# A change to a kernel

A Trainium2 kernel in raw Bass for eight cores. Each change is traced through the code before it is run; then its result is given, and at the end why.

## The inputs

From the reference program:

~~~python
kernel_name = 'mk_adaln_d1_jaxref_1024_f83685'
def setup_inputs(seed: int = 0):
    np.random.seed(seed)
    _w = jnp.asarray
    def _L0_attn_setup():
        import jax, jax.numpy as jnp
        import numpy as np
        B, S, D_IN = (4, 2048, 1024)
        D_Q = D_K = D_V = 1024
        key = jax.random.key(seed)
        ks = jax.random.split(key, 6)
        s = lambda d: 1.0 / np.sqrt(d)
        return {'x': jax.random.normal(ks[0], (B, S, D_IN), dtype=jnp.float32), 'Wk': jax.random.normal(ks[1], (D_K, D_IN), dtype=jnp.float32) * s(D_IN), 'Wq': jax.random.normal(ks[2], (D_Q, D_IN), dtype=jnp.float32) * s(D_IN), 'Wv': jax.random.normal(ks[3], (D_V, D_IN), dtype=jnp.float32) * s(D_IN), 'Wa': jax.random.normal(ks[4], (D_Q, D_K), dtype=jnp.float32) * s(D_K), 'Wb': jax.random.normal(ks[5], (D_V, D_V), dtype=jnp.float32) * s(D_V)}
    _L0_attn_in = _L0_attn_setup()
    def _L0_ffn_setup():
        import jax, jax.numpy as jnp
        import numpy as np
        BITS = 8
        LORA_RANK = 16
        LORA_ALPHA = 32
        SCALING = LORA_ALPHA / LORA_RANK
        def fake_quant_weight(w, bits=BITS):
            qmax = 2.0 ** (bits - 1) - 1
            scale = jnp.max(jnp.abs(w)) / qmax
            wq = jnp.clip(jnp.round(w / scale), -qmax - 1, qmax) * scale
            return w + jax.lax.stop_gradient(wq - w)
        def qat_lora_linear(x, W, b, A, B):
            Wq = fake_quant_weight(W)
            base = jnp.einsum('bsi,oi->bso', x, Wq) + b
            lora = jnp.einsum('bsr,or->bso', jnp.einsum('bsi,ri->bsr', x, A), B)
            return base + SCALING * lora
        key = jax.random.key(seed)
        ks = jax.random.split(key, 9)
        d, f = (1024, 4096)
        s_in = 1.0 / np.sqrt(d)
        s_ff = 1.0 / np.sqrt(f)
        return {'hidden_states': jax.random.normal(ks[0], (4, 2048, d), jnp.float32), 'W_fc': jax.random.normal(ks[1], (f, d), jnp.float32) * s_in, 'b_fc': jnp.zeros((f,), jnp.float32), 'A_fc': jax.random.normal(ks[2], (LORA_RANK, d), jnp.float32) * s_in, 'B_fc': jnp.zeros((f, LORA_RANK), jnp.float32), 'W_proj': jax.random.normal(ks[3], (d, f), jnp.float32) * s_ff, 'b_proj': jnp.zeros((d,), jnp.float32), 'A_proj': jax.random.normal(ks[4], (LORA_RANK, f), jnp.float32) * s_ff, 'B_proj': jnp.zeros((d, LORA_RANK), jnp.float32)}
    _L0_ffn_in = _L0_ffn_setup()
    _L0_c = _w((lambda *s: np.random.randn(*s).astype(np.float32) * 0.05)(4, 1024))
    _L0_wmod = _w((lambda *s: np.random.randn(*s).astype(np.float32) * 0.05)(1024, 6 * 1024) * (1024 ** -0.5))
    _d = {
        "L0_attn_x": _L0_attn_in["x"],
        "L0_attn_Wk": _L0_attn_in["Wk"],
        "L0_attn_Wq": _L0_attn_in["Wq"],
        "L0_attn_Wv": _L0_attn_in["Wv"],
        "L0_attn_Wa": _L0_attn_in["Wa"],
        "L0_attn_Wb": _L0_attn_in["Wb"],
        "L0_ffn_W_fc": _L0_ffn_in["W_fc"],
        "L0_ffn_b_fc": _L0_ffn_in["b_fc"],
        "L0_ffn_A_fc": _L0_ffn_in["A_fc"],
        "L0_ffn_B_fc": _L0_ffn_in["B_fc"],
        "L0_ffn_W_proj": _L0_ffn_in["W_proj"],
        "L0_ffn_b_proj": _L0_ffn_in["b_proj"],
        "L0_ffn_A_proj": _L0_ffn_in["A_proj"],
        "L0_ffn_B_proj": _L0_ffn_in["B_proj"],
        "L0_c": _L0_c,
        "L0_wmod": _L0_wmod,
    }
    _x0 = _d["L0_attn_x"]
    _d["L0_attn_x"] = jax.random.normal(jax.random.fold_in(jax.random.key(seed), 1), (4, 4096, 1024), dtype=_x0.dtype)
    del _x0
    return _d
~~~

## The kernel

This version passes the check below. Parts that the changes do not touch are left out, as marked.

~~~python
import numpy as np
import ml_dtypes
import concourse.bass as bass
import concourse.mybir as mybir
from concourse.bass_utils import run_bass_kernel_spmd
from concourse.alu_op_type import AluOpType as OP
from contextlib import ExitStack
F32 = mybir.dt.float32
BF16 = mybir.dt.bfloat16
AF = mybir.ActivationFunctionType
AX = mybir.AxisListType
S, OWN, D, FF, R = 4096, 2048, 1024, 4096, 16
NCH = 8
NQT = 16
NKT = 32
MAGIC = 12582912.0
SEG = ("sa", "ca", "ga", "sb", "cb", "gb")
SEG_COL = {"sa": 0, "ca": 1, "ga": 2, "sb": 3, "cb": 4, "gb": 5}
MACS = [8, 0, 8, 8, 8] + [0] * 11
AMAX_A = [0, 0, 3, 3, 3, 4, 4, 4, 4] + [0] * 7
AMAX_B = [0, 0, 2, 2, 2, 9, 8, 8, 8] + [0] * 7
QUANT_A = [0] * 10 + [2, 2, 2, 2, 2, 2]
QUANT_B = [0] * 9 + [6, 8, 8, 8, 8, 8, 6]
I_FIN = 9
NQO = 6
LOADS = []
FREED = []
SLOT = []
RING0 = (0, 1, 2, 3, 10, 11, 12, 13, 4, 5, 6, 7)
RING1 = (4, 5, 6, 7, 0, 1, 2, 3)
def _stage(kind, k, sem, count, slot):
    LOADS.append((kind, k))
    FREED.append((sem, count))
    SLOT.append(slot)
def _wm(k, slot):
    _stage("wm", k, "mac", k + 1, slot)
def _x(k, slot):
    _stage("x", k, "xnp" if k % 2 else "xn", k // 2 + 1, slot)
for _c in range(8):
    _stage("wa", _c, "wa", _c + 1, RING0[len(LOADS) % 12])
    _stage("wq", _c, "wq", _c + 1, RING0[len(LOADS) % 12])
for _c in range(8):
    _stage("wk", _c, "wk", _c + 1, RING0[len(LOADS) % 12])
for _k in range(4):
    _x(_k, RING0[len(LOADS) % 12])
for _k in range(16):
    _wm(_k, RING0[len(LOADS) % 12])
    if _k % 4 == 3:
        _x(4 + _k // 4, RING0[len(LOADS) % 12])
for _k in range(8, 32):
    _x(_k, RING1[len(LOADS) % 8])
N_X = len(LOADS)
for _k in range(8):
    _wm(16 + _k, len(LOADS) % 4)
for _c in range(8):
    _stage("wb", _c, "wb", _c + 1, len(LOADS) % 4)
for _c in range(8):
    _stage("wv", _c, "wv", _c + 1, len(LOADS) % 4)
N_START = len(LOADS)
RING = (0, 1, 2, 3, 8, 9)
_n = {"wm": 24, "am": 0, "qz": 0}
def _fill(kind, count):
    for _ in range(count):
        k = _n[kind]
        sem = {"wm": "mac", "am": "amx", "qz": "qz2"}[kind]
        _stage(kind, k, sem, k + 1, RING[(len(LOADS) - N_START) % 6])
        _n[kind] = k + 1
N_IT = []
for _i in range(NQT):
    _fill("am", AMAX_A[_i])
    _fill("qz", QUANT_A[_i])
    if _i == I_FIN:
        for _k in range(4):
            _stage("lo", _k, "lora", _k + 1, RING[(len(LOADS) - N_START) % 6])
    if _i >= 2:
        _fill("wm", MACS[_i])
    _fill("am", AMAX_B[_i])
    _fill("qz", QUANT_B[_i])
    N_IT.append(len(LOADS))
PLACE = {what: n for n, what in enumerate(LOADS)}
BEFORE, USES = [], []
for _m in range(len(LOADS)):
    _same = [j for j in range(_m) if SLOT[j] == SLOT[_m]]
    BEFORE.append(_same[-1] if _same else None)
    USES.append(len(_same) + 1)
SEMS = (
    "ld0", "kset", "silu", "st0", "st1", "st2", "st3", "st4", "st5", "st6", "st7", "st8", "st9", "st10", "st11", "st12", "st13",
    "wa", "wq", "wk", "wv", "wb", "mac", "mpe", "mev", "gbst",
    "t2mm", "t2a", "mmm", "ma", "vmm", "vev",
    "bns", "lnv", "lstd", "rstd", "nmean", "xn", "xnp", "xtr", "kfe", "hown", "qmm", "qev",
    "qb0", "qb1", "qb2", "qb3", "ql0", "ql1",
    "sA", "sB", "mA", "nm", "expA", "expB", "corr", "resc", "linv",
    "trA", "trB", "tAe", "tBe", "pv", "ahv", "aht", "ahe", "op", "x1v", "ln2",
    "xr", "x1s0", "x1s1", "x1s2", "x1s3",
    "gmx", "amx", "amr", "amst", "amg", "fin", "lora", "qz1", "qz2",
    "qf0", "qf1", "qf2", "qf3", "qf4", "qf5", "qp0", "qp1", "qp2", "qp3", "qp4", "qp5",
    "std2", "rs2", "wf0", "wf1", "wf2", "wf3", "wf4", "wf5", "wf6", "wf7",
    "wp0", "wp1", "wp2", "wp3", "gbl", "gbs", "fx0", "fx1", "fxn", "ftr", "fh2",
    "l1mm", "l1e", "fc", "gelu", "l2mm", "l2e", "pj", "pjm", "rl0", "rl1", "radd",
    "outv", "outd0", "outd1",
)
def build():
    nc = bass.Bass("TRN2", target_bir_lowering=False, dynamic_dma_scratch_size=4096)
    def dram(name, shape, dt, kind):
        return nc.dram_tensor(name, shape, dt, kind=kind).ap()
    def din(name, shape, dt=F32):
        return dram(name, shape, dt, "ExternalInput")
    x_in = din("x_in", [S, D])
    ccol_in = din("ccol_in", [128, 8])
    wmod_in = din("wmod_in", [D, 6 * D])
    wk_in = din("wk_in", [D, D])
    wq_in = din("wq_in", [D, D])
    wv_in = din("wv_in", [8, 128, 1024])
    wa_in = din("wa_in", [D, D])
    wbT_in = din("wbT_in", [D, D])
    wfcT_in = din("wfcT_in", [D, FF])
    wpjT_in = din("wpjT_in", [FF, D])
    bfc_in = din("bfc_in", [128, 32])
    bpj_in = din("bpj_in", [1, D])
    lora_in = din("lora_in", [4, 128, 1024])
    idb_in = din("idb_in", [128, 128], BF16)
    out_hbm = dram("out", [OWN, D], F32, "ExternalOutput")
    x1_hbm = dram("x1_sc", [OWN, D], F32, "Internal")
    q_hbm = dram("q_sc", [NQT, 128, NCH, 128], BF16, "Internal")
    wfq_hbm = dram("wfq_sc", [D, FF], BF16, "Internal")
    wpq_hbm = dram("wpq_sc", [FF, D], BF16, "Internal")
    gb_hbm = dram("gb_sc", [1, D], F32, "Internal")
    am_hbm = dram("am_sc", [128, 2], F32, "Internal")
    es = ExitStack()
    def sb(name, cols, dt=F32):
        return es.enter_context(nc.sbuf_tensor(name, [128, cols], dt))
    KF = sb("KF", 32768, BF16)
    VT = sb("VT", 32768, BF16)
    R2 = sb("R2", 8192, BF16)
    R1 = sb("R1", 8192, BF16)
    R3 = sb("R3", 8192, BF16)
    ST = sb("ST", 4096)
    XR = sb("XR", 1024)
    MA = sb("MA", 2048)
    BC = sb("BC", 2304)
    QS = sb("QS", 2048, BF16)
    idb = sb("idb", 128, BF16)
    ones = sb("ones", 128)
    epsc = sb("epsc", 1)
    ccol = sb("ccol", 8)
    scol = sb("scol", 8)
    bfc = sb("bfc", 32)
    cols = {n: sb(n + "_col", 8) for n in ("sa", "ca", "sb", "cb")}
    bst = sb("bst", 24)
    mv = sb("mv", 64)
    std1 = sb("std1", 32)
    rstd1 = sb("rstd1", 32)
    nmr1 = sb("nmr1", 32)
    mv2 = sb("mv2", 32)
    std2 = sb("std2", 16)
    rstd2 = sb("rstd2", 16)
    mcol = sb("mcol", 16)
    lcol = sb("lcol", 16)
    amt = sb("amt", 64)
    amr = sb("amr", 2)
    amg = sb("amg", 2)
    inv = sb("inv", 2)
    inv2 = sb("inv2", 2)
    qsc = sb("qsc", 2)
    def stg(n):
        t = SLOT[n]
        if t < 4:
            return ST[:, t * 1024:(t + 1) * 1024]
        if t < 8:
            return R2[:, (t - 4) * 2048:(t - 3) * 2048].bitcast(F32)
        if t < 10:
            return R3[:, (t - 8) * 2048:(t - 7) * 2048].bitcast(F32)
        return VT[:, 8192 + (t - 10) * 2048:8192 + (t - 9) * 2048].bitcast(F32)
    wa_sb, wq_sb = VT[:, 16384:24576], VT[:, 24576:32768]
    wk_sb, t2_sb = KF[:, 16384:24576], KF[:, 24576:32768]
    wb_sb, wv_sb = R3[:], R1[:]
    m_sb, wvb = R1[:], R1[:]
    alphaA, alphaB, alphaT = R2[:, 0:2048], R2[:, 2048:4096], R2[:, 4096:8192]
    acc = [MA[:, 0:1024], MA[:, 1024:2048]]
    ga_bc = BC[:, 0:1024]
    amb = BC[:, 0:256]
    ah = BC[:, 1024:1536].bitcast(BF16)
    ahT = BC[:, 1536:2048].bitcast(BF16)
    qout = [MA[:, 0:512].bitcast(BF16), MA[:, 512:1024].bitcast(BF16)] + [
        R3[:, 4096 + j * 1024:4096 + (j + 1) * 1024] for j in range(4)]
    afc = BC[:, 0:512].bitcast(BF16)
    bfcB = BC[:, 512:1024].bitcast(BF16)
    apj = BC[:, 2048:2304].bitcast(BF16)
    bpjB = MA[:, 1024:1536].bitcast(BF16)
    l1 = MA[:, 1536:1792].bitcast(BF16)
    l2 = MA[:, 1792:2048].bitcast(BF16)
    hid_tiles = [R2, R1]
    gbs_bc, gbb_bc = ST[:, 2048:3072], ST[:, 3072:4096]
    res = [MA[:, 0:1024], XR[:]]
    tmp = BC[:, 1024:1536]
    def hid(oc):
        return hid_tiles[oc // 16][:, (oc % 16) * 512:(oc % 16 + 1) * 512]
    def q_bank(n):
        return n % 4 if n < 24 else 4 + n % 2
    def tokens_after(n):
        if n < 8:
            return 8 + n // 2 if n % 2 == 1 else None
        return n + 4 if n < 24 else None
    def qring(n):
        t = n % 8
        if t < 4:
            return BC[:, 1024 + t * 256:1024 + (t + 1) * 256].bitcast(BF16)
        return XR[:, (t - 4) * 256:(t - 3) * 256].bitcast(BF16)
    def h2(tb):
        return R3[:, (tb % 2) * 4096:(tb % 2 + 1) * 4096]
    def kf(half, ic, t0, n):
        o = half * 16384 + ic * 2048 + t0
        return KF[:, o:o + n]
    def kf_tile(kt):
        half, t0 = kt // 16, (kt % 16) * 128
        return KF[:, half * 16384:(half + 1) * 16384].rearrange(
            "p (i t) -> p i t", i=8)[:, :, t0:t0 + 128]
    PS = es.enter_context(nc.psum_tensor("PS", [128, 4096], F32))
    def bank(b):
        return PS[:, b * 512:(b + 1) * 512]
    def bankT(b):
        return PS[:, b * 512:(b + 1) * 512].bitcast(BF16)
    pE = PS[:, 0:2048]
    pO = PS[:, 2048:3072]
    BO, BTA, BTB = 4, 6, 7
    COL_BANK = {0: 4, 1: 5, 3: 7, 4: 7}
    sm = {n: es.enter_context(nc.semaphore("s_" + n)) for n in SEMS}
    def st_wait(e, n):
        e.wait_ge(sm["st%d" % SLOT[n]], 16 * USES[n])
    def seg_src(k):
        seg, kc = SEG[k // 8], k % 8
        c0 = SEG_COL[seg] * 1024
        return wmod_in[kc * 128:(kc + 1) * 128, c0:c0 + 1024]
    def w_src(k):
        if k < 32:
            ic, fq = k // 4, k % 4
            return wfcT_in[ic * 128:(ic + 1) * 128, fq * 1024:(fq + 1) * 1024]
        return wpjT_in[(k - 32) * 128:(k - 31) * 128, :]
    def w_dst(k):
        if k < 32:
            ic, fq = k // 4, k % 4
            return wfq_hbm[ic * 128:(ic + 1) * 128, fq * 1024:(fq + 1) * 1024]
        return wpq_hbm[(k - 32) * 128:(k - 31) * 128, :]
    def src_of(kind, k):
        if kind == "wm":
            return seg_src(k)
        if kind == "x":
            return x_in[k * 128:(k + 1) * 128, :]
        if kind in ("am", "qz"):
            return w_src(k)
        if kind == "lo":
            return lora_in[k]
        if kind == "wv":
            return wv_in[k]
        w = {"wa": wa_in, "wq": wq_in, "wk": wk_in, "wb": wbT_in}[kind]
        return w[k * 128:(k + 1) * 128, :]
    def qstore_sem(k):
        return "q%s%d" % ("f" if k < 32 else "p", k % NQO)
    def qstore_count(k):
        return sum(1 for j in range(0 if k < 32 else 32, k + 1) if j % NQO == k % NQO)
    def all_stored(e, ks):
        for j in range(NQO):
            e.wait_ge(sm[qstore_sem(max(k for k in ks if k % NQO == j))],
                      16 * qstore_count(max(k for k in ks if k % NQO == j)))
    with nc.Block() as blk:
        @blk.sync
        def _(e):
            e.dma_start(out=ccol[:], in_=ccol_in).then_inc(sm["ld0"], 16)
            e.dma_start(out=idb[:], in_=idb_in).then_inc(sm["ld0"], 16)
            e.dma_start(out=bfc[:], in_=bfc_in).then_inc(sm["ld0"], 16)
            def load(n):
                if BEFORE[n] is not None:
                    e.wait_ge(sm[FREED[BEFORE[n]][0]], FREED[BEFORE[n]][1])
                if SLOT[n] in (8, 9) and BEFORE[n] is None:
                    e.wait_ge(sm["vmm"], 16)
                e.dma_start(out=stg(n), in_=src_of(*LOADS[n])
                            ).then_inc(sm["st%d" % SLOT[n]], 16)
            n_q = PLACE[("x", 20)]
            for n in range(n_q):
                load(n)
            e.wait_ge(sm["qb0"], 16 * 8)
            for i in range(2):
                e.dma_start(out=QS[:, i * 1024:(i + 1) * 1024], in_=q_hbm[i]
                            ).then_inc(sm["ql%d" % i], 16)
            for n in range(n_q, N_START):
                load(n)
            n = N_START
            for i in range(NQT):
                if i >= 1 and i + 1 < NQT:
                    e.wait_ge(sm["sB"], i)
                    if (i + 1) % 4 == 0:
                        e.wait_ge(sm["qb%d" % ((i + 1) // 4)], 16 * 8)
                    p = (i + 1) % 2
                    e.dma_start(out=QS[:, p * 1024:(p + 1) * 1024], in_=q_hbm[i + 1]
                                ).then_inc(sm["ql%d" % p], 16)
                while n < N_IT[i]:
                    load(n)
                    n += 1
            all_stored(e, range(32))
            e.wait_ge(sm["sB"], NQT)
            e.wait_ge(sm["hown"], 4)
            wf3 = wfq_hbm.rearrange("(i p) f -> p i f", p=128)
            kf3 = KF[:].rearrange("p (i f) -> p i f", i=8)
            def wf_load(j):
                e.dma_start(out=kf3[:, :, j * 512:(j + 1) * 512],
                            in_=wf3[:, :, j * 512:(j + 1) * 512]).then_inc(sm["wf%d" % j], 16)
            def fx_load(kt):
                if kt >= 2:
                    e.wait_ge(sm["fxn"], kt - 1)
                e.dma_start(out=ST[:, (kt % 2) * 1024:(kt % 2 + 1) * 1024],
                            in_=x1_hbm[kt * 128:(kt + 1) * 128, :]
                            ).then_inc(sm["fx%d" % (kt % 2)], 16)
            wf_load(0)
            e.wait_ge(sm["qz2"], 64)
            e.wait_ge(sm["x1s0"], 64)
            fx_load(0)
            fx_load(1)
            wf_load(1)
            e.wait_ge(sm["gbst"], 16)
            e.dma_start(out=gbs_bc, in_=gb_hbm.to_broadcast([128, D])
                        ).then_inc(sm["gbl"], 16)
            e.dma_start(out=gbb_bc, in_=bpj_in.to_broadcast([128, D])).then_inc(sm["gbl"], 16)
            wf_load(2)
            fx_load(2)
            wf_load(3)
            fx_load(3)
            for j in range(4, 8):
                wf_load(j)
            all_stored(e, range(32, 64))
            e.wait_ge(sm["pv"], NQT)
            wp3 = wpq_hbm.rearrange("(h p) o -> p h o", p=128)
            vt3 = VT[:].rearrange("p (h o) -> p h o", h=32)
            for j in range(4):
                e.dma_start(out=vt3[:, j * 8:(j + 1) * 8, :], in_=wp3[:, j * 8:(j + 1) * 8, :]
                            ).then_inc(sm["wp%d" % j], 16)
            for tb in range(4):
                for tt in range(4):
                    kt = tb * 4 + tt
                    s = kt % 2
                    if kt >= 2:
                        e.wait_ge(sm["outd%d" % s], 16 * (kt // 2))
                    if kt == 1:
                        e.wait_ge(sm["x1s3"], 64)
                        e.wait_ge(sm["ln2"], 16)
                    e.dma_start(out=res[s], in_=x1_hbm[kt * 128:(kt + 1) * 128, :]
                                ).then_inc(sm["rl%d" % s], 16)
                    if tb < 3:
                        if tt == 0:
                            e.wait_ge(sm["x1s%d" % (tb + 1)], 64)
                        fx_load(kt + 4)
        @blk.gpsimd
        def _(e):
            e.memset(ones[:], 1.0)
            e.memset(epsc[:], 1e-5).then_inc(sm["kset"], 1)
            def cast(kind, c, dst):
                n = PLACE[(kind, c)]
                st_wait(e, n)
                e.tensor_copy(out=dst[:, c * 1024:(c + 1) * 1024], in_=stg(n)
                              ).then_inc(sm[kind], 1)
            for c in range(8):
                cast("wq", c, wq_sb)
            for c in range(8):
                cast("wk", c, wk_sb)
            e.wait_ge(sm["qmm"], 32)
            for c in range(8):
                cast("wb", c, wb_sb)
            for c in range(8):
                cast("wv", c, wv_sb)
            def quant_store(k):
                e.wait_ge(sm["qz2"], k + 1)
                e.dma_start(out=w_dst(k), in_=qout[k % NQO]).then_inc(sm[qstore_sem(k)], 16)
            qk = 0
            for i in range(NQT + 2):
                t = i - 2
                if i == 5:
                    e.wait_ge(sm["mev"], 6)
                    e.dma_start(out=gb_hbm, in_=ga_bc[0:1, :]).then_inc(sm["gbst"], 16)
                if t >= 0:
                    if t == 0:
                        for b in range(4):
                            e.wait_ge(sm["qb%d" % b], 16 * 8)
                    else:
                        e.wait_ge(sm["x1s%d" % ((t - 1) // 4)], 16 * ((t - 1) % 4 + 1))
                        e.wait_ge(sm["ln2"], t)
                    e.dma_start(out=XR[:], in_=x_in[t * 128:(t + 1) * 128, :]
                                ).then_inc(sm["xr"], 16)
                if i == I_FIN:
                    e.wait_ge(sm["amr"], 2)
                    e.dma_start(out=am_hbm, in_=amr[:]).then_inc(sm["amst"], 16)
                    e.wait_ge(sm["amst"], 16)
                    e.wait_ge(sm["gbst"], 16)
                    e.dma_start(out=amb, in_=am_hbm.rearrange("p m -> (p m)")[None, :]
                                .to_broadcast([128, 256])).then_inc(sm["amg"], 16)
                if t >= 0:
                    e.wait_ge(sm["x1v"], 2 * (t + 1))
                    e.dma_start(out=x1_hbm[t * 128:(t + 1) * 128, :], in_=XR[:]
                                ).then_inc(sm["x1s%d" % (t // 4)], 16)
                if i < NQT:
                    for _j in range(QUANT_A[i] + QUANT_B[i]):
                        quant_store(qk)
                        qk += 1
            e.wait_ge(sm["gbs"], 2)
            for kt in range(16):
                s = kt % 2
                e.wait_ge(sm["rl%d" % s], 16 * (kt // 2 + 1))
                e.tensor_tensor(out=res[s], in0=res[s], in1=gbb_bc, op=OP.add
                                ).then_inc(sm["radd"], 1)
                if kt >= 1:
                    e.wait_ge(sm["outv"], 2 * kt)
                    e.dma_start(out=out_hbm[(kt - 1) * 128:kt * 128, :], in_=res[(kt - 1) % 2]
                                ).then_inc(sm["outd%d" % ((kt - 1) % 2)], 16)
            e.wait_ge(sm["outv"], 32)
            e.dma_start(out=out_hbm[15 * 128:16 * 128, :], in_=res[1]
                        ).then_inc(sm["outd1"], 16)
            e.wait_ge(sm["outd0"], 16 * 8)
            e.wait_ge(sm["outd1"], 16 * 8)
            e.engine_nop()
        @blk.vector
        def _(e):
            def mac(k):
                n = PLACE[("wm", k)]
                seg, kc = k // 8, k % 8
                st_wait(e, n)
                if kc == 0:
                    if seg >= 2:
                        e.wait_ge(sm["mpe"], seg - 1)
                    if k == 0:
                        e.wait_ge(sm["silu"], 1)
                    e.tensor_scalar(out=acc[seg % 2], in0=stg(n), scalar1=scol[:, 0:1],
                                    scalar2=None, op0=OP.mult).then_inc(sm["mac"], 1)
                else:
                    e.wait_ge(sm["mac"], k)
                    e.scalar_tensor_tensor(out=acc[seg % 2], in0=stg(n),
                                           scalar=scol[:, kc:kc + 1], in1=acc[seg % 2],
                                           op0=OP.mult, op1=OP.add).then_inc(sm["mac"], 1)
            def col_evict(seg):
                e.wait_ge(sm["mpe"], seg + 1)
                e.tensor_scalar(out=cols[SEG[seg]][:], in0=bank(COL_BANK[seg])[:, 0:8],
                                scalar1=1.0 if SEG[seg] in ("ca", "cb") else 0.0,
                                scalar2=None, op0=OP.add).then_inc(sm["mev"], 1)
            def gate_evict(seg, nself):
                e.wait_ge(sm["mpe"], seg + 1)
                e.tensor_copy(out=ga_bc, in_=pO).then_inc(sm["gmx"], 1)
                e.wait_ge(sm["gmx"], 3 * nself - 2)
                e.scalar_tensor_tensor(out=acc[seg % 2], in0=ga_bc, scalar=-1.0, in1=ga_bc,
                                       op0=OP.mult, op1=OP.max).then_inc(sm["gmx"], 1)
                e.tensor_scalar(out=ga_bc, in0=ga_bc, scalar1=0.0, scalar2=2.0, op0=OP.is_ge,
                                op1=OP.mult)
                e.wait_ge(sm["gmx"], 3 * nself - 1)
                e.tensor_scalar(out=acc[seg % 2], in0=acc[seg % 2], scalar1=0.25, scalar2=None, op0=OP.max
                                ).then_inc(sm["gmx"], 1)
                e.wait_ge(sm["gmx"], 3 * nself)
                e.scalar_tensor_tensor(out=ga_bc, in0=ga_bc, scalar=-1.0, in1=acc[seg % 2],
                                       op0=OP.add, op1=OP.mult).then_inc(sm["mev"], 1)
            def ln_stats(k):
                n = PLACE[("x", k)]
                st_wait(e, n)
                o = (k % 2) * 12
                e.bn_stats(out=bst[:, o:o + 6], in_=stg(n)[:, 0:512])
                e.bn_stats(out=bst[:, o + 6:o + 12], in_=stg(n)[:, 512:1024]
                           ).then_inc(sm["bns"], 1)
                e.wait_ge(sm["bns"], k + 1)
                e.bn_aggr(out=mv[:, 2 * k:2 * k + 2], in_=bst[:, o:o + 12]).then_inc(sm["lnv"], 1)
# ... lines 464 to 497 left out
                    ln_apply(k - 1)
            for j in range(16):
                mac(j)
                if j % 4 == 3:
                    k = 4 + j // 4
                    ln_stats(k)
                    ln_apply(k - 1)
                if j == 13:
                    col_evict(0)
            ln_apply(7)
            col_evict(1)
            own_block(0)
            for k in range(8, 32):
                ln_stats(k)
                if k > 8:
                    ln_apply(k - 1)
                if k in (9, 14, 21):
                    own_block({9: 1, 14: 2, 21: 3}[k])
            ln_apply(31)
            def amax(k):
                n = PLACE[("am", k)]
                st_wait(e, n)
                e.tensor_reduce(out=amt[:, k:k + 1], in_=stg(n), axis=AX.X, op=OP.max,
                                apply_absolute_value=True).then_inc(sm["amx"], 1)
            def quant1(k):
                n = PLACE[("qz", k)]
                st_wait(e, n)
                e.tensor_scalar(out=stg(n), in0=stg(n), scalar1=inv[:, k // 32:k // 32 + 1],
                                scalar2=MAGIC, op0=OP.mult, op1=OP.add).then_inc(sm["qz1"], 1)
            def scales():
                e.wait_ge(sm["amx"], 64)
                for m in range(2):
                    e.tensor_reduce(out=amr[:, m:m + 1], in_=amt[:, m * 32:(m + 1) * 32],
                                    axis=AX.X, op=OP.max).then_inc(sm["amr"], 1)
            def scales2():
                e.wait_ge(sm["amg"], 16)
                e.tensor_reduce(out=amg[:], in_=amb.rearrange("p (q m) -> p m q", m=2),
                                axis=AX.X, op=OP.max).then_inc(sm["fin"], 1)
                e.wait_ge(sm["fin"], 1)
                e.reciprocal(out=inv2[:], in_=amg[:]).then_inc(sm["fin"], 1)
                e.tensor_scalar(out=qsc[:], in0=amg[:], scalar1=1.0 / 127.0, scalar2=None,
                                op0=OP.mult).then_inc(sm["fin"], 1)
                e.wait_ge(sm["fin"], 2)
                e.tensor_scalar(out=inv[:], in0=inv2[:], scalar1=127.0, scalar2=None,
                                op0=OP.mult).then_inc(sm["fin"], 1)
                e.tensor_scalar(out=inv2[:], in0=inv2[:], scalar1=254.0, scalar2=None,
                                op0=OP.mult).then_inc(sm["fin"], 1)
                e.wait_ge(sm["fin"], 5)
            def lora_ops():
                e.memset(l1, 0.0)
                e.memset(l2, 0.0)
                for k, (dst, w, sc) in enumerate(((afc, 1024, None), (bfcB, 1024, inv2[:, 0:1]),
                                                  (apj, 512, None), (bpjB, 1024, inv2[:, 1:2]))):
                    n = PLACE[("lo", k)]
                    st_wait(e, n)
                    if sc is None:
                        e.tensor_copy(out=dst, in_=stg(n)[:, 0:w]).then_inc(sm["lora"], 1)
                    else:
                        e.tensor_scalar(out=dst, in0=stg(n)[:, 0:w], scalar1=sc, scalar2=None,
                                        op0=OP.mult).then_inc(sm["lora"], 1)
            def head_scale(t):
                e.wait_ge(sm["aht"], t + 1)
                for ic in range(8):
                    i_ = e.tensor_scalar(out=ahT[:, ic * 128:(ic + 1) * 128],
                                         in0=bankT(BTB)[:, ic * 128:(ic + 1) * 128],
                                         scalar1=cols["ca"][:, ic:ic + 1],
                                         scalar2=cols["sa"][:, ic:ic + 1],
                                         op0=OP.mult, op1=OP.add)
                i_.then_inc(sm["ahe"], 1)
            def residual(t):
                e.wait_ge(sm["xr"], 16 * (t + 1))
                for vc in range(2):
                    e.wait_ge(sm["op"], 2 * t + vc + 1)
                    e.tensor_tensor(out=XR[:, vc * 512:(vc + 1) * 512], in0=bank(BO + vc),
                                    in1=XR[:, vc * 512:(vc + 1) * 512], op=OP.add
                                    ).then_inc(sm["x1v"], 1)
                e.wait_ge(sm["x1v"], 2 * t + 2)
                e.bn_stats(out=bst[:, 0:6], in_=XR[:, 0:512])
                e.bn_stats(out=bst[:, 6:12], in_=XR[:, 512:1024]).then_inc(sm["bns"], 1)
                e.wait_ge(sm["bns"], 33 + t)
                e.bn_aggr(out=mv2[:, 2 * t:2 * t + 2], in_=bst[:, 0:12]).then_inc(sm["ln2"], 1)
            def sums(t):
                c, m = (t % 2) * 8, (t % 2) * 8
                e.wait_ge(sm["expB"], t + 1)
                e.scalar_tensor_tensor(out=lcol[:, c + 2:c + 3], in0=lcol[:, c:c + 1],
                                       scalar=mcol[:, m + 4:m + 5], in1=lcol[:, c + 1:c + 2],
                                       op0=OP.mult, op1=OP.add).then_inc(sm["linv"], 1)
                e.wait_ge(sm["linv"], 2 * t + 1)
                e.reciprocal(out=lcol[:, c + 3:c + 4], in_=lcol[:, c + 2:c + 3]
                             ).then_inc(sm["linv"], 1)
            def evict_a(i, g):
                e.wait_ge(sm["trA"], 2 * i + g + 1)
                e.tensor_copy(out=alphaT[:, g * 1024:(g + 1) * 1024], in_=bankT(BTA)
                              ).then_inc(sm["tAe"], 1)
            mk, ak, qk = 16, 0, 0
            for i in range(NQT):
                m = (i % 2) * 8
                if i >= 1:
                    sums(i - 1)
                if i == 5:
                    gate_evict(5, 2)
                if i >= 2:
                    head_scale(i - 2)
                for _j in range(AMAX_A[i]):
                    amax(ak)
                    ak += 1
                for _j in range(QUANT_A[i]):
                    quant1(qk)
                    qk += 1
                if i >= 2:
                    residual(i - 2)
                if i == 3 or i == 4:
                    col_evict(i)
                e.wait_ge(sm["sA"], i + 1)
                e.tensor_reduce(out=mcol[:, m:m + 1], in_=pE, axis=AX.X, op=OP.max, negate=True
                                ).then_inc(sm["mA"], 1)
                if i == 1:
                    gate_evict(2, 1)
                if i == I_FIN:
                    scales2()
                    lora_ops()
                for _j in range(MACS[i]):
                    mac(mk)
                    mk += 1
                for _j in range(AMAX_B[i]):
                    amax(ak)
                    ak += 1
                for _j in range(QUANT_B[i]):
                    quant1(qk)
                    qk += 1
                e.wait_ge(sm["sB"], i + 1)
                e.tensor_reduce(out=mcol[:, m + 2:m + 3], in_=pE, axis=AX.X, op=OP.max,
                                negate=True).then_inc(sm["nm"], 1)
                e.wait_ge(sm["nm"], 3 * i + 1)
                e.tensor_tensor(out=mcol[:, m + 1:m + 2], in0=mcol[:, m:m + 1],
                                in1=mcol[:, m + 2:m + 3], op=OP.min).then_inc(sm["nm"], 1)
                e.wait_ge(sm["nm"], 3 * i + 2)
                e.tensor_tensor(out=mcol[:, m + 3:m + 4], in0=mcol[:, m + 1:m + 2],
                                in1=mcol[:, m:m + 1], op=OP.subtract).then_inc(sm["nm"], 1)
                e.wait_ge(sm["corr"], i + 1)
                e.tensor_scalar(out=alphaA, in0=alphaA, scalar1=mcol[:, m + 4:m + 5],
                                scalar2=None, op0=OP.mult).then_inc(sm["resc"], 1)
                if i == 1:
                    for g in range(16):
                        e.wait_ge(sm["vmm"], (g // 2) * 2 + 2)
                        if g == 0:
                            e.wait_ge(sm["mev"], 3)
                        o = g * 512
                        e.tensor_tensor(out=wvb[:, o:o + 512],
                                        in0=bank((6, 7, 4, 5)[g % 4]),
                                        in1=ga_bc[:, (g % 2) * 512:(g % 2 + 1) * 512], op=OP.mult
                                        ).then_inc(sm["vev"], 1)
                evict_a(i, 0)
                evict_a(i, 1)
                if i == I_FIN - 1:
                    scales()
            sums(15)
            head_scale(14)
            residual(14)
            def ff_norm(kt):
                e.wait_ge(sm["fx%d" % (kt % 2)], 16 * (kt // 2 + 1))
                if kt >= 2:
                    e.wait_ge(sm["ftr"], kt - 1)
                e.tensor_scalar(out=QS[:, (kt % 2) * 1024:(kt % 2 + 1) * 1024],
                                in0=ST[:, (kt % 2) * 1024:(kt % 2 + 1) * 1024],
                                scalar1=mv2[:, 2 * kt:2 * kt + 1], scalar2=rstd2[:, kt:kt + 1],
                                op0=OP.subtract, op1=OP.mult).then_inc(sm["fxn"], 1)
            def ff_evict(kt):
                tb, tt = kt // 4, kt % 4
                e.wait_ge(sm["ftr"], kt + 1)
                if tb >= 2 and tt == 0:
                    e.wait_ge(sm["fc"], 32 * (tb - 1))
                for ic in range(8):
                    o = ic * 512 + tt * 128
                    i_ = e.tensor_scalar(out=h2(tb)[:, o:o + 128],
                                         in0=bankT(BTA + kt % 2)[:, ic * 128:(ic + 1) * 128],
                                         scalar1=cols["cb"][:, ic:ic + 1],
                                         scalar2=cols["sb"][:, ic:ic + 1],
                                         op0=OP.mult, op1=OP.add)
                i_.then_inc(sm["fh2"], 1)
            def ff_l1(tb):
                e.wait_ge(sm["l1mm"], tb + 1)
                e.tensor_copy(out=l1, in_=bank(BTA)).then_inc(sm["l1e"], 1)
            e.wait_ge(sm["qz2"], 64)
            all_stored(e, range(32, 64))
            e.wait_ge(sm["std2"], 1)
            e.reciprocal(out=rstd2[:, 0:14], in_=std2[:, 0:14]).then_inc(sm["rs2"], 1)
            e.wait_ge(sm["rs2"], 1)
            ff_norm(0)
            for kt in range(4):
                if kt + 1 < 4:
                    ff_norm(kt + 1)
                ff_evict(kt)
            ff_l1(0)
            head_scale(15)
            residual(15)
            e.wait_ge(sm["gbl"], 32)
            e.tensor_tensor(out=gbb_bc, in0=gbs_bc, in1=gbb_bc, op=OP.mult).then_inc(sm["gbs"], 1)
            e.wait_ge(sm["gbs"], 1)
            e.tensor_scalar(out=gbs_bc, in0=gbs_bc, scalar1=qsc[:, 1:2], scalar2=None,
                            op0=OP.mult).then_inc(sm["gbs"], 1)
            e.wait_ge(sm["std2"], 2)
            e.reciprocal(out=rstd2[:, 14:16], in_=std2[:, 14:16]).then_inc(sm["rs2"], 1)
            e.wait_ge(sm["rs2"], 2)
            e.wait_ge(sm["gbs"], 2)
            for tb in range(4):
                e.wait_ge(sm["l2mm"], 4 * (tb + 1))
                if tb > 0:
                    e.wait_ge(sm["pj"], 8 * tb)
                for j in range(4):
                    e.tensor_copy(out=l2[32 * j:32 * j + 16, :],
                                  in_=bank(0)[32 * j:32 * j + 16, :]).then_inc(sm["l2e"], 1)
                for tt in range(4):
                    kt = tb * 4 + tt
                    if tb < 3:
                        ff_norm(kt + 4)
                    for vc in range(2):
                        e.wait_ge(sm["pj"], 2 * kt + vc + 1)
                        if kt * 2 + vc > 0:
                            e.wait_ge(sm["outv"], 2 * kt + vc)
                        e.tensor_tensor(out=tmp, in0=bank(BO + vc),
                                        in1=gbs_bc[:, vc * 512:(vc + 1) * 512], op=OP.mult
                                        ).then_inc(sm["pjm"], 1)
                        e.wait_ge(sm["pjm"], 2 * kt + vc + 1)
                        e.wait_ge(sm["radd"], kt + 1)
                        e.tensor_tensor(out=res[kt % 2][:, vc * 512:(vc + 1) * 512], in0=tmp,
                                        in1=res[kt % 2][:, vc * 512:(vc + 1) * 512], op=OP.add
                                        ).then_inc(sm["outv"], 1)
                    if tb < 3:
                        ff_evict(kt + 4)
                if tb < 3:
                    ff_l1(tb + 1)
        @blk.scalar
        def _(e):
            e.wait_ge(sm["ld0"], 48)
            e.activation(out=scol[:], in_=ccol[:], func=AF.Silu).then_inc(sm["silu"], 1)
            def cast(kind, c, dst):
                n = PLACE[(kind, c)]
                st_wait(e, n)
                e.activation(out=dst[:, c * 1024:(c + 1) * 1024], in_=stg(n), func=AF.Copy
                             ).then_inc(sm[kind], 1)
            def std_dev(k):
                e.wait_ge(sm["lnv"], k + 1)
                e.activation(out=std1[:, k:k + 1], in_=mv[:, 2 * k + 1:2 * k + 2], func=AF.Sqrt,
                             bias=epsc[:, 0:1]).then_inc(sm["lstd"], 1)
            def keys(k):
                e.wait_ge(sm["xtr"], k + 1)
                if k == 16:
                    e.wait_ge(sm["mmm"], 16)
                e.activation(out=kf_tile(k),
                             in_=bankT(BTA + k % 2).rearrange("p (i t) -> p i t", i=8),
                             func=AF.Copy).then_inc(sm["kfe"], 1)
            def ln_apply(k):
                n = PLACE[("x", k)]
                st_wait(e, n)
                e.wait_ge(sm["nmean"], k // 2 + 1)
                if k == 17:
                    e.wait_ge(sm["t2mm"], 16)
                e.activation(out=VT[:, k * 1024:(k + 1) * 1024], in_=stg(n), func=AF.Identity,
                             scale=rstd1[:, k:k + 1], bias=nmr1[:, k:k + 1]
                             ).then_inc(sm["xnp"], 1)
            def queries(n):
                oc = n % 8
                e.wait_ge(sm["qmm"], n + 1)
                if n >= 8 and n % 8 == 0:
                    e.wait_ge(sm["qb%d" % (n // 8 - 1)], 16 * 8)
                e.activation(out=qring(n), in_=bank(q_bank(n)), func=AF.Copy,
                             scale=cols["ca"][:, oc:oc + 1]).then_inc(sm["qev"], 1)
            def query_store(n):
                b, oc = n // 8, n % 8
                e.wait_ge(sm["qev"], n + 1)
                e.dma_start(out=q_hbm[b * 4:(b + 1) * 4, :, oc, :].rearrange("a p q -> p a q"),
                            in_=qring(n).rearrange("p (a q) -> p a q", a=4)
                            ).then_inc(sm["qb%d" % b], 16)
            def fold1(g):
                e.wait_ge(sm["t2mm"], g + 1)
                e.activation(out=t2_sb[:, g * 512:(g + 1) * 512], in_=bank(g % 8), func=AF.Copy
                             ).then_inc(sm["t2a"], 1)
            def fold2(g):
                e.wait_ge(sm["mmm"], g + 1)
                e.activation(out=m_sb[:, g * 512:(g + 1) * 512], in_=bank(g % 6), func=AF.Copy
                             ).then_inc(sm["ma"], 1)
# ... lines 780 to 807 left out
            def next_tokens(k):
                if k + 3 < 32:
                    std_dev(k + 3)
                if k + 2 < 32 and k % 2 == 1:
                    ln_apply(k + 2)
                keys(k)
# ... lines 814 to 823 left out
            def evict_b(i, g):
                e.wait_ge(sm["trB"], 2 * i + g + 1)
                o = 2048 + g * 1024
                e.activation(out=alphaT[:, o:o + 1024], in_=bankT(BTA), func=AF.Copy
                             ).then_inc(sm["tBe"], 1)
            def quant2(k):
                e.wait_ge(sm["qz1"], k + 1)
                if k >= NQO:
                    e.wait_ge(sm[qstore_sem(k - NQO)], 16 * qstore_count(k - NQO))
                if k == 0:
                    e.wait_ge(sm["mev"], 6)
                e.activation(out=qout[k % NQO], in_=stg(PLACE[("qz", k)]), func=AF.Copy,
                             bias=-MAGIC).then_inc(sm["qz2"], 1)
            def heads(i):
                c = (i % 2) * 8
                e.wait_ge(sm["pv"], i + 1)
                e.wait_ge(sm["linv"], 2 * i + 2)
                if i >= 1:
                    e.wait_ge(sm["aht"], i)
                e.activation(out=ah, in_=pO, func=AF.Copy, scale=lcol[:, c + 3:c + 4]
                             ).then_inc(sm["ahv"], 1)
            qk = 0
            for i in range(NQT):
                m, c = (i % 2) * 8, (i % 2) * 8
                if i >= 1:
# ... lines 849 to 915 left out
        def _(e):
            def mm(out, lhsT, rhs, k, n):
                return e.matmul(out=out, lhsT=lhsT, rhs=rhs, start=(k == 0), stop=(k == n - 1))
            def t2(g, c):
                kc, h = g // 2, g % 2
                return mm(bank(g % 8), wa_sb[:, c * 1024 + kc * 128:c * 1024 + (kc + 1) * 128],
                          wq_sb[:, c * 1024 + h * 512:c * 1024 + (h + 1) * 512], c, 8)
# ... lines 923 to 934 left out
            def tokens(k):
                e.wait_ge(sm["xnp" if k % 2 else "xn"], k // 2 + 1)
                if k == 0:
                    e.wait_ge(sm["ld0"], 48)
                if k >= 2:
                    e.wait_ge(sm["kfe"], k - 1)
                for ic in range(8):
                    i_ = e.transpose(out=bankT(BTA + k % 2)[:, ic * 128:(ic + 1) * 128],
                                     in_=VT[:, k * 1024 + ic * 128:k * 1024 + (ic + 1) * 128],
                                     identity=idb[:])
                i_.then_inc(sm["xtr"], 1)
# ... lines 946 to 958 left out
            def mod_cols(seg):
                e.wait_ge(sm["mac"], 8 * (seg + 1))
                for ic in range(8):
                    i_ = e.matmul(out=bank(COL_BANK[seg])[:, ic:ic + 1],
                                  lhsT=acc[seg % 2][:, ic * 128:(ic + 1) * 128],
                                  rhs=ones[:, 0:1], start=True, stop=True)
                i_.then_inc(sm["mpe"], 1)
            def mod_gate(seg):
                e.wait_ge(sm["mac"], 8 * (seg + 1))
                for h in range(2):
                    i_ = e.matmul(out=bank(BO + h), lhsT=ones[:],
                                  rhs=acc[seg % 2][:, h * 512:(h + 1) * 512],
                                  start=True, stop=True)
                i_.then_inc(sm["mpe"], 1)
            def vfold(ic):
                for h in range(2):
                    b_ = (6, 7, 4, 5)[(2 * ic + h) % 4]
                    for c in range(8):
                        i_ = mm(bank(b_),
                                wv_sb[:, ic * 1024 + c * 128:ic * 1024 + (c + 1) * 128],
                                wb_sb[:, c * 1024 + h * 512:c * 1024 + (h + 1) * 512], c, 8)
                    i_.then_inc(sm["vmm"], 1)
# ... lines 981 to 1007 left out
            def scores(i, half, part):
                p = i % 2
                for oc in (2 * part, 2 * part + 1):
                    for jb in range(4):
                        i_ = mm(bank(jb), QS[:, p * 1024 + oc * 128:p * 1024 + (oc + 1) * 128],
                                kf(half, oc, jb * 512, 512), oc, 8)
                if part == 3:
                    i_.then_inc(sm["sB" if half else "sA"], 1)
            def flip(alpha, g, sem):
                for j in range(8):
                    jb = g * 8 + j
                    i_ = e.transpose(out=bankT(BTA)[:, j * 128:(j + 1) * 128],
                                     in_=alpha[:, jb * 128:(jb + 1) * 128], identity=idb[:])
                i_.then_inc(sm[sem], 1)
            def values(i, j0, j1):
                for jc in range(j0, j1):
                    for vc in range(2):
                        i_ = mm(bank(BO + vc), alphaT[:, jc * 128:(jc + 1) * 128],
                                VT[:, jc * 1024 + vc * 512:jc * 1024 + (vc + 1) * 512], jc, 32)
                if j1 == 32:
                    i_.then_inc(sm["pv"], 1)
            def heads_t(t):
                e.wait_ge(sm["ahv"], t + 1)
                for ic in range(8):
                    i_ = e.transpose(out=bankT(BTB)[:, ic * 128:(ic + 1) * 128],
                                     in_=ah[:, ic * 128:(ic + 1) * 128], identity=idb[:])
                i_.then_inc(sm["aht"], 1)
            def out_proj(t):
                e.wait_ge(sm["ahe"], t + 1)
                for vc in range(2):
                    for ic in range(8):
                        i_ = mm(bank(BO + vc), ahT[:, ic * 128:(ic + 1) * 128],
                                wvb[:, ic * 1024 + vc * 512:ic * 1024 + (vc + 1) * 512], ic, 8)
                    i_.then_inc(sm["op"], 1)
            e.wait_ge(sm["qev"], 24)
            e.wait_ge(sm["kfe"], 16)
            for i in range(NQT):
                e.wait_ge(sm["ql%d" % (i % 2)], 16 * (i // 2 + 1))
                if i == 5:
# ... lines 1047 to 1117 left out
            def ff_tokens(kt):
                e.wait_ge(sm["fxn"], kt + 1)
                if kt >= 2:
                    e.wait_ge(sm["fh2"], kt - 1)
                for ic in range(8):
                    i_ = e.transpose(out=bankT(BTA + kt % 2)[:, ic * 128:(ic + 1) * 128],
                                     in_=QS[:, (kt % 2) * 1024 + ic * 128:
                                            (kt % 2) * 1024 + (ic + 1) * 128], identity=idb[:])
                i_.then_inc(sm["ftr"], 1)
            def ff_l1(tb):
                e.wait_ge(sm["fh2"], 4 * (tb + 1))
                if tb == 0:
                    e.wait_ge(sm["lora"], 4)
                for ic in range(8):
                    i_ = mm(bank(BTA), afc[:, ic * 128:(ic + 1) * 128],
                            h2(tb)[:, ic * 512:(ic + 1) * 512], ic, 8)
                i_.then_inc(sm["l1mm"], 1)
# ... lines 1135 to 1210 left out
_NC_CACHE = {}
def _get_nc():
    if "nc" not in _NC_CACHE:
        _NC_CACHE["nc"] = build()
    return _NC_CACHE["nc"]
def kernel(L0_attn_x, L0_attn_Wk, L0_attn_Wq, L0_attn_Wv, L0_attn_Wa, L0_attn_Wb,
           L0_ffn_W_fc, L0_ffn_b_fc, L0_ffn_A_fc, L0_ffn_B_fc, L0_ffn_W_proj,
           L0_ffn_b_proj, L0_ffn_A_proj, L0_ffn_B_proj, L0_c, L0_wmod):
    def f32(a):
        return np.ascontiguousarray(np.asarray(a, dtype=np.float32))
# ... lines 1221 to 1223 left out
    a_pj, b_pjB = f32(L0_ffn_A_proj), f32(L0_ffn_B_proj)
    lora = np.zeros((4, 128, 1024), np.float32)
    for j in range(4):
        for ic in range(8):
            lora[0, :, ic * 128 + 32 * j:ic * 128 + 32 * j + R] = \
                a_fc[:, ic * 128:(ic + 1) * 128].T
        for g in range(8):
            oc = 4 * g + j
            lora[1, 32 * j:32 * j + R, g * 128:(g + 1) * 128] = \
                b_fcB[oc * 128:(oc + 1) * 128, :].T
    for hc in range(32):
        lora[2, :, hc * 16:(hc + 1) * 16] = a_pj[:, hc * 128:(hc + 1) * 128].T
    for j in range(4):
        lora[3, 32 * j:32 * j + R, :] = b_pjB.T
    common = {
        "wmod_in": f32(L0_wmod),
# ... lines 1240 to 1248 left out
        "bpj_in": f32(np.asarray(L0_ffn_b_proj).reshape(1, D)),
        "lora_in": lora,
        "idb_in": np.eye(128, dtype=ml_dtypes.bfloat16),
    }
# ... lines 1253 to 1269 left out
~~~

## The check

Each version is built for the chip and then run in the instruction-level simulator with its race detector on. The run must end, and the outputs must be finite and agree with the reference within bounds. A version can fail by a data race, a semaphore race, a deadlock, NaN or inf, wrong values, a read of memory that it has not written, or a refusal by the build. The simulator fills memory that was never written with NaN and refuses most reads of bytes that still belong to an earlier tile.

## Change 1, to the kernel above

~~~diff
--- before.py
+++ after.py
@@ -69,13 +69,13 @@
 for _i in range(NQT):
     _fill("am", AMAX_A[_i])
     _fill("qz", QUANT_A[_i])
-    if _i == I_FIN:
-        for _k in range(4):
-            _stage("lo", _k, "lora", _k + 1, RING[(len(LOADS) - N_START) % 6])
     if _i >= 2:
         _fill("wm", MACS[_i])
     _fill("am", AMAX_B[_i])
     _fill("qz", QUANT_B[_i])
+    if _i == NQT - 1:
+        for _k in range(4):
+            _stage("lo", _k, "lora", _k + 1, (8, 9, 2, 3)[_k])
     N_IT.append(len(LOADS))
 PLACE = {what: n for n, what in enumerate(LOADS)}
 BEFORE, USES = [], []
@@ -317,6 +317,7 @@
             fx_load(1)
             wf_load(1)
             e.wait_ge(sm["gbst"], 16)
+            e.wait_ge(sm["lora"], 4)
             e.dma_start(out=gbs_bc, in_=gb_hbm.to_broadcast([128, D])
                         ).then_inc(sm["gbl"], 16)
             e.dma_start(out=gbb_bc, in_=bpj_in.to_broadcast([128, D])).then_inc(sm["gbl"], 16)
@@ -615,7 +616,6 @@
                     gate_evict(2, 1)
                 if i == I_FIN:
                     scales2()
-                    lora_ops()
                 for _j in range(MACS[i]):
                     mac(mk)
                     mk += 1
@@ -651,6 +651,7 @@
                 evict_a(i, 1)
                 if i == I_FIN - 1:
                     scales()
+            lora_ops()
             sums(15)
             head_scale(14)
             residual(14)
~~~

### Trace

1. The diff, hunk by hunk.
- Schedule: the four "lo" entries leave iteration 9 and are appended at `_i == NQT - 1`, with fixed slots (8, 9, 2, 3). Slots 8 and 9 are R3[:, 0:4096]; slots 2 and 3 are ST[:, 2048:4096].
- Sync engine: `e.wait_ge(sm["lora"], 4)` is added before the `gbs_bc` and `gbb_bc` loads.
- Vector: `lora_ops()` is removed after `scales2()` at i = 9.
- Vector: `lora_ops()` is added after the 16-iteration loop, before `sums(15)`.

2. Ring arithmetic. After N_START come 24 "wm" (24 to 47), 64 "am" (25 + 39) and 64 "qz" (12 + 52) loads, 152 in all. Removing "lo" from the middle shifts later "qz" slots by four places, but `SLOT`, `FREED`, `BEFORE` and `USES` are all derived from the list. The "qz" k sits at index 88 + k: k = 58 is 146, 146 % 6 = 2, slot 2; k = 59 slot 3; k = 60 slot 8; k = 61 slot 9; k = 62 slot 0; k = 63 slot 1.

3. Reuse of those slots. `load(n)` waits for `FREED[BEFORE[n]]`: lo 0 needs qz2 61, lo 1 needs 62, lo 2 needs 59, lo 3 needs 60. `qz2` comes from `quant2` alone, in k order on the scalar engine, after `qz1`. Each tile is therefore scaled in place and read before its bytes are replaced. `st_wait` uses 16 * USES per slot, and the previous load of a slot was consumed before the next was issued, so no foreign increment meets the wait.

4. Can `lora_ops` block something that its loads need? The chain is vector, st8/st9, sync, qz2 62, scalar `quant2(61)`. `quant1(58..63)` runs at i = 15, before the new call. `quant2(61)` also needs the store of k = 55, issued by gpsimd at i = 14. Even the store of k = 56, at gpsimd i = 15, needs only x1v 28 from `residual(13)`, which vector does at i = 15 before the call. Sync at i = 15 has no query load, since i + 1 = 16.

5. Does scalar reach `quant2(61)` without `sums(15)`? Its loop body is left out. A constraint is printed: `quant1(63)` needs slot 1, freed by `quant2(57)`, before vector waits for `corr` 16; at i = 14, with eight B tiles (48 to 55), `quant1(54)` needs `quant2(48)`. So B tiles are converted before `corr` within an iteration. `heads(14)` needs linv 30 from `sums(14)`, also earlier. Only `heads(15)` needs `sums(15)`. Nothing printed forms a cycle, though the exact place of `quant2(58..63)` is unseen.

6. The sync wait. Before it stand qz2 64, x1s0 64 and gbst 16. `lora_ops` needs none of the sync work below it, so lora 4 arrives. It holds back the writes to ST[:, 2048:4096] until lo 2 and lo 3 have been read. `fx_load(0)` and `fx_load(1)` precede it but touch only slots 0 and 1, whose last readers are covered by qz2 64.

7. Who overwrites slots 8 and 9? h2(0) is R3[:, 0:4096], written by `ff_evict(0)` on vector, later than the reads in `lora_ops`. The Trainium skill's PSUM page says VectorE's queue is strict FIFO, so `ff_norm(0)`'s increment of `fxn` covers those reads. `ff_evict(0)` waits `ftr` behind `ff_norm(0)`, and PE raises `ftr` only after its wait for `fxn` 1. `qout` uses R3[:, 4096:8192] and MA[:, 0:1024], disjoint.

8. Are the destinations free later? afc and bfcB are BC[:, 0:1024]: `amb` was read by `scales2` at i = 9, and the DMA of `ga_bc` finished before `amg`. bpjB, l1 and l2 are MA[:, 1024:2048], i.e. acc[1], last used in `gate_evict(5, 2)` at i = 5. apj is BC[:, 2048:2304], touched by no other name; ah, ahT and tmp stop at 2048. `inv2` is complete at fin 5 and not rewritten.

9. Readers and partial writes. PE `ff_l1(0)` waits lora 4, so afc is ready; `ff_group` is partly left out, but its low-rank input comes after that point. l1 is copied by vector after `l1mm`, which follows lora 4. The l2 memset precedes the four increments, and l2's rows come only after `l2mm`. All operands keep engines, dtypes and shapes; no allocation grows.

10. Weighing. No race or overwritten tile appears. The riskiest new access is the lo 2 / lo 3 pair in the bytes of `gbs_bc` and `gbb_bc`, closed by the added lora wait; the remaining doubt is a stall through the unseen scalar loop, which step 5 makes unlikely. The forecast is a pass.

Verdict before the run: it passes the check (chance of passing: 88 in 100).

### Result

The version passed the check. It also gave the right result on a Trainium2 chip.

## Why change 1 passed

A near version failed with a data race:

~~~text
RaceCondition: Single-core race (core 0)
WRITE(ST) without proper synchronization with prior op WRITE(ST) that updates s_st2 to 624, but this WRITE only waited on s_st2 >= 608. Both are SDMA packets (numbered per (queue, engine) ring, over the whole run, in the order their producers registered them): prior is packets on HWDGE queue of SP (qSPDynamicHW) engines 0,1,2,3,4,5,6,7,8,9,10,11,12,13,14,15 (#267 on engine 0); current is packets on HWDGE queue of SP (qSPDynamicHW) engines 0,1,2,3,4,5,6,7,8,9,10,11,12,13,14,15 (#275 on engine 0): same ring (engine 0), but no packet from #267 up to (not including) #275 carries DMB or WB, and a b [cut]
[cut]
~~~

From that version to this one:

~~~diff
--- before.py
+++ after.py
@@ -76,5 +76,5 @@
     if _i == NQT - 1:
         for _k in range(4):
-            _stage("lo", _k, "lora", _k + 1, RING[(len(LOADS) - N_START) % 6])
+            _stage("lo", _k, "lora", _k + 1, (8, 9, 2, 3)[_k])
     N_IT.append(len(LOADS))
 PLACE = {what: n for n, what in enumerate(LOADS)}
@@ -318,4 +318,5 @@
             wf_load(1)
             e.wait_ge(sm["gbst"], 16)
+            e.wait_ge(sm["lora"], 4)
             e.dma_start(out=gbs_bc, in_=gb_hbm.to_broadcast([128, D])
                         ).then_inc(sm["gbl"], 16)
~~~

The riskiest bytes are ST[:, 2048:4096]. There "lo" 2 and "lo" 3 land in slots 2 and 3, and the same sync queue later loads `gbs_bc` and `gbb_bc`. `e.wait_ge(sm["lora"], 4)` keeps them apart: `lora` reaches 4 only after vector has waited for each load and read it.

The near version lacks that wait, and its ring expression starts at 152 % 6 = 2, so "lo" 0 and 1 took slots 2 and 3. Slot 2 is used 7 + 6 + 25 = 38 times before them, which is 608. "lo" 0 is use 39, which is 624. `qz2` 64 covers 608 but says nothing about 624.

The packet numbers fit. After #267 come three "lo" loads, `wf_load(0)`, `fx_load(0)`, `fx_load(1)` and `wf_load(1)`, so #275 is the `gbs_bc` load, which is also the first DMA after "lo" 0 on that queue to write slot 2's bytes.

The slot tuple alone does not remove the hazard: "lo" 2 is now the 624 load of slot 2. The new wait does, against both the landing and the reading. A build with the tuple but without the wait was not run.

The rule comes from the message and from the Trainium skill's DMA page: two DMAs on one queue that write the same bytes are not ordered, and need a completed wait between them. No cycle arises, since `lora_ops()` depends on no sync work below that wait.

The trace in hindsight. Step 6 decided it: the `lora` wait holds back the `gbs_bc` and `gbb_bc` loads, and step 10 named that as the riskiest pair. The slot numbers in steps 2 and 3 recount correctly.

Step 4 is false in "needs only x1v 28": that store also stands behind `x1s3` 16, `ln2` 13 and its own `qz2` 57, all met without `lora_ops()`.

Step 5 is false in "So B tiles are converted before `corr`": the slot argument shows this only for 48 and 49 at i = 14, whose slots `quant1(54)` and `quant1(55)` reuse. For 58 to 63 it shows nothing, and the scalar loop is left out. The pass settles that open stall.

Step 9 calls `ff_group` "partly left out", but no line of it is printed. That its low-rank input comes after the `lora` wait is therefore not shown by the code, and rests on the pass.

To carry over. When staged loads move to the end of a ring, recount which later DMA on the same queue rewrites their slots, and require a wait on the consumer's count, because waits inherited from the earlier last load stop one use short.
